# A change to a kernel

A Trainium2 kernel in Tile. Each change is traced through the code before it is run; then its result is given, and at the end why.

## The inputs

From the reference program:

~~~python
kernel_name = 'mk_decoder_preln_d1_seqx_r2_2d5325'
~~~

The reference program's inputs, by name, type and shape:

~~~text
x: float32 [4, 2048, 512]
ctx_1024: float32 [4, 128, 512]
mask_BxS2_bf1: bool [4, 128]
L0_attn_qkv_w: float32 [1536, 512]
L0_attn_qkv_b: float32 [1536]
L0_attn_out_w: float32 [512, 512]
L0_attn_out_b: float32 [512]
L0_xattn_Wq: float32 [512, 512]
L0_xattn_bq: float32 [512]
L0_xattn_Wk: float32 [512, 512]
L0_xattn_bk: float32 [512]
L0_xattn_Wv: float32 [512, 512]
L0_xattn_bv: float32 [512]
L0_xattn_Wo: float32 [512, 512]
L0_xattn_bo: float32 [512]
L0_ffn_Win: float32 [512, 64]
L0_ffn_bin_: float32 [64]
L0_ffn_W1: float32 [64, 16]
L0_ffn_b1: float32 [64, 16]
L0_ffn_W2: float32 [64, 16]
L0_ffn_b2: float32 [64]
L0_ffn_Wout: float32 [64, 512]
L0_ffn_bout: float32 [512]
~~~

## The kernel

This version passes the check below. Parts that the changes do not touch are left out, as marked.

~~~python
# ... lines 1 to 3 stand in the diff
import concourse.tile as tile
from concourse import mybir
from concourse.masks import make_identity
from concourse._compat import with_exitstack
F32 = mybir.dt.float32
F32R = mybir.dt.float32r
AF = mybir.ActivationFunctionType
ALU = mybir.AluOpType
AX = mybir.AxisListType
PSUM = bass.MemoryType.PSUM
DRAM = bass.MemoryType.DRAM
P = 128
EPS = 1e-5
MASKED_BIAS = -10000.0
MASK_FILL = -1e8
@with_exitstack
def decoder_layer(
    ctx: ExitStack,
# ... lines 22 to 37 left out
    win: bass.AP,
    bin_: bass.AP,
    w1: bass.AP,
    b1: bass.AP,
    w2: bass.AP,
    b2: bass.AP,
    wout: bass.AP,
    bout: bass.AP,
    out: bass.AP,
):
    nc = tc.nc
    T, L, E = x.shape
    KV = ctx_t.shape[2]
    M, INNER = w1.shape
    H = 16
    D = E // H
    NC = E // P
    HC = P // D
    NB = L // P
    NT = 4
    N = NT * P
    NU = L // N
    NJ = INNER // 2
    SCALE = 1.0 / math.sqrt(D)
    def pool(where, name, bufs, side="left", **kw):
        return where.enter_context(tc.tile_pool(name=name, bufs=bufs, side=side, reuse_waits="tile", **kw))
    const = ctx.enter_context(tc.tile_pool(name="const", bufs=1))
    dram = ctx.enter_context(tc.tile_pool(name="dram", bufs=1, space=DRAM))
    def move(eng, out, in_):
        out, in_ = (a.bitcast(F32) if a.dtype == F32R else a for a in (out, in_))
        eng.dma_start(out=out, in_=in_)
    def all_partitions(src, n, name, pool, dtype=F32):
# ... lines 70 to 74 left out
        with nc.allow_non_contiguous_dma(reason="a bias, once"):
            nc.gpsimd.dma_start(out=t, in_=src.rearrange("(c p) -> p c", p=P))
        return t
    def column(src):
        return src.rearrange("(m o) -> m o", o=1)
    def split3_parts(ps, lh, ll, rh, rl, n):
        for c in range(n):
            nc.tensor.matmul(ps, lh(c), rh(c), start=(c == 0), stop=False)
            nc.tensor.matmul(ps, lh(c), rl(c), start=False, stop=False)
            nc.tensor.matmul(ps, ll(c), rh(c), start=False, stop=(c == n - 1))
            yield
    def split3(*args):
        for _ in split3_parts(*args):
            pass
    ident = const.tile([P, P], F32, name="ident")
    make_identity(nc, ident)
    neg_half = const.tile([P, NT], F32, name="neg_half")
# ... lines 92 to 94 left out
    wo_d = [dram.tile([P, NC, E], F32, name=f"wo_d{i}") for i in range(2)]
    win_d = [dram.tile([P, NC, 2 * M], F32, name=f"win_d{i}") for i in range(2)]
    wout_d = [dram.tile([P, E], F32, name=f"wout_d{i}") for i in range(2)]
    units = [(t, u) for t in range(T) for u in range(NU)]
    NN = len(units)
    x1b = [dram.tile([P, NT, E], F32, name=f"x1b_{n}") for n in range(NN)]
    q_d = [dram.tile([2, E, N], F32, name=f"q_d{n}") for n in range(NN)]
    a_d = [dram.tile([P, NC, N], F32, name=f"a_d{n}") for n in range(NN)]
# ... lines 103 to 105 left out
    bias_d = dram.tile([P, E], F32, name="bias_d")
    def layernorm(xt, pool):
        n = len(xt)
        stats = pool.tile([P, n, 6], F32, name="stats")
        mv = pool.tile([P, n, 2], F32, name="mv")
        rstd = pool.tile([P, n], F32, name="rstd")
        shift = pool.tile([P, n], F32, name="shift")
        for i in range(n):
            nc.vector.bn_stats(stats[:, i, :], xt[i])
            nc.vector.bn_aggr(mv[:, i, :], stats[:, i, :])
        nc.vector.tensor_scalar(rstd, mv[:, :, 1], EPS, None, ALU.add)
        nc.gpsimd.tensor_tensor(rstd, rstd, neg_half[:, 0:n], ALU.pow)
        nc.vector.scalar_tensor_tensor(shift, mv[:, :, 0], -1.0, rstd, ALU.mult, ALU.mult)
        return rstd, shift
    def normalised(xt, i, rstd, shift, pool):
        xn = pool.tile([P, E], F32, name="xn")
        nc.scalar.activation(
            xn, xt, AF.Identity, bias=shift[:, i : i + 1], scale=rstd[:, i : i + 1]
        )
        return xn
    def transposed(dh, dl, src, pool, name):
        ps = pool.tile([P, NC, P], F32, name=name)
        for c in range(NC):
            nc.tensor.transpose(ps[:, c, :], src[:, c * P : (c + 1) * P], ident)
        nc.scalar.copy(dh, ps)
        nc.vector.tensor_tensor(dl, ps, dh, ALU.subtract)
    def front(tiles, i, dst, pool, ps_pool, name, count=2):
        rstd, shift = layernorm(tiles[i : i + count], pool)
        xns = [normalised(tiles[i + k], k, rstd, shift, pool) for k in range(count)]
        yield
        for k in range(count):
            cols = slice((i + k) * P, (i + k + 1) * P)
            transposed(dst[0][:, :, cols], dst[1][:, :, cols], xns[k], ps_pool, name)
            yield
    def pair(pool, name):
        return (
            pool.tile([P, NC, N], F32R, name=name + "h"),
            pool.tile([P, NC, N], F32R, name=name + "l"),
        )
    def exhaust(g):
        for _ in g:
            pass
    qctx = ctx.enter_context(ExitStack())
    order = sorted(range(NN), key=lambda n: units[n][1])
    fronts = []
    loaded = {}
    qp = {}
    def first_front():
        qp["four"] = pool(qctx, "fourq", 4, "right")
        qp["two"] = pool(qctx, "twoq", 2, "right")
        qp["xp"] = pool(qctx, "xpq", 8, "right")
        qp["tr"] = pool(qctx, "ps_trq", 2, "right", space=PSUM)
        qp["mm"] = pool(qctx, "ps_mmq", 3, "right", space=PSUM)
        wts = pool(qctx, "wtsq", 1, "right")
        qp["wq"] = [wts.tile([P, NC, E], F32R, name=f"wq{i}") for i in range(2)]
        unit_load(order[0])
        unit_load(order[1])
        for dst, src in zip(qp["wq"], wq_d):
            move(nc.scalar, out=dst, in_=src)
        qp["bq"] = per_feature(bq, "bq_sb", wts)
        nc.vector.tensor_scalar(qp["bq"], qp["bq"], SCALE, None, ALU.mult)
    def unit_load(n):
        t, u = units[n]
        tiles = loaded[n] = []
        for i in range(NT):
            xt = qp["xp"].tile([P, E], F32, name="xt")
            nc.sync.dma_start(out=xt, in_=x1[u * NT + i][t])
            tiles.append(xt)
    def unit_front(n):
        dst = pair(qp["two"], "x")
        exhaust(front(loaded[n], 0, dst, qp["four"], qp["tr"], "tr", NT))
        return dst
    def unit_queries(n, xt):
        xh, xl = xt
        wqh, wql = qp["wq"]
        bq_sb = qp["bq"]
# ... lines 182 to 188 stand in the diff
                lambda c: xh[:, c, :],
                lambda c: xl[:, c, :],
                NC,
            )
            q = qp["four"].tile([P, 2, N], F32R, name="q")
            nc.scalar.activation(q[:, 0, :], ps, AF.Identity, bias=bq_sb[:, f : f + 1])
            nc.vector.scalar_tensor_tensor(
                q[:, 1, :], ps, bq_sb[:, f : f + 1], q[:, 0, :], ALU.add, ALU.subtract
            )
            move(nc.sync, out=q_d[n][:, fs, :].rearrange("r p n -> p r n"), in_=q)
    with ExitStack() as actx:
        xp = pool(actx, "xp", 11)
        late = pool(actx, "late", 1)
        late2 = pool(actx, "late2", 2)
        stage = pool(actx, "stage", 2)
        ps_tra = pool(actx, "ps_tra", 1, space=PSUM)
        ps_o = pool(actx, "ps_o", 2, space=PSUM)
        ectx = actx.enter_context(ExitStack())
        one = pool(ectx, "one", 1)
        two = pool(ectx, "two", 2)
        three = pool(ectx, "three", 3)
        wts = pool(ectx, "wts", 1)
        ps_tr = pool(ectx, "ps_tr", 1, space=PSUM)
        ps_a = pool(ectx, "ps_a", 3, space=PSUM)
        ps_mm = pool(ectx, "ps_mm", 1, space=PSUM)
        def split_weight(src, dh, dl, scale=1.0, use=None, rows=P, n=E):
            st = stage.tile([P, n], F32, name=f"st{n}")
            nc.sync.dma_start(out=st[:rows], in_=src)
            if scale == 1.0:
                nc.scalar.copy(dh, st)
                nc.gpsimd.tensor_tensor(dl, st, dh, ALU.subtract)
            else:
                nc.scalar.mul(dh, st, scale)
                nc.vector.scalar_tensor_tensor(dl, st, scale, dh, ALU.mult, ALU.subtract)
            if use is not None:
                use(st)
        def load(b, ts=range(T)):
            xs = state.setdefault(b, dict(x=[]))["x"]
            for t in ts:
                xt = xp.tile([P, E], F32, name="xt")
                nc.sync.dma_start(out=xt, in_=x[t, b * P : (b + 1) * P, :])
                xs.append(xt)
        def split_raw(dh, dl, raw, eng, scale=1.0):
            if scale == 1.0:
                nc.scalar.copy(dh, raw)
                eng.tensor_tensor(dl, raw, dh, ALU.subtract)
            else:
                nc.scalar.mul(dh, raw, scale)
                nc.vector.scalar_tensor_tensor(dl, raw, scale, dh, ALU.mult, ALU.subtract)
        state = {}
        load(0, (0,))
        wh = wts.tile([P, NC, 3 * E], F32R, name="wh")
        wl = wts.tile([P, NC, 3 * E], F32R, name="wl")
        woh = late.tile([P, NC, E], F32R, name="woh")
        wol = late.tile([P, NC, E], F32R, name="wol")
        raws = [late2.tile([P, 6, E], F32, name="v") for _ in range(2)]
        for i in range(3):
            for c in range(NC):
                cols = slice(i * E, (i + 1) * E)
                half, slot = divmod(i * NC + c, 6)
# ... lines 249 to 282 left out
        def statistics(b, ts=range(T)):
            s = state[b]
            rstd, shift = layernorm([s["x"][t] for t in ts], two)
            for k, t in enumerate(ts):
                s["ln", t] = (k, rstd, shift)
        def features(b, t):
            s = state[b]
            xn = normalised(s["x"][t], *s["ln", t], two)
            xh = three.tile([P, NC, P], F32R, name="xh")
            xl = three.tile([P, NC, P], F32R, name="xl")
            transposed(xh, xl, xn, ps_tr, "trx")
            s[t] = (xh, xl)
        def scores(b, t):
# ... lines 296 to 303 left out
            xh, xl = s[t]
            q = two.tile([P, E], F32, name="q")
            for i, dst in enumerate((q, k[:, t, :], v[:, (0, 1, 3, 4)[t], :])):
                ps = ps_a.tile([P, E], F32, name="mma")
                cols = slice(i * E, (i + 1) * E)
# ... lines 309 to 338 left out
        def softmax(b):
            sc = state[b]["sc"]
            mx = two.tile([P, T, H], F32, name="mx")
# ... lines 342 to 348 left out
        def attend(b, t):
            s = state[b]
            v, sc, xt = s["v"], s["sc"], s["x"][t]
# ... lines 352 to 362 left out
            at = late2.tile([P, 1, E], F32, name="at")
            if t < 2:
                eng = nc.gpsimd
# ... lines 366 to 370 left out
            else:
                eng = nc.vector
# ... lines 373 to 378 left out
            ah = late2.tile([P, NC, P], F32R, name="ah")
            al = late2.tile([P, NC, P], F32R, name="al")
# ... lines 381 to 395 left out
        def prepare_b(step):
            if step == 1:
                for c in range(NC):
                    h = stage.tile([P, E], F32R, name="sth")
                    lo = stage.tile([P, E], F32R, name="stl")
# ... lines 401 to 403 left out
            elif step == 0:
                def to_dram(c, st):
                    h = stage.tile([P, E], F32R, name="sth")
                    lo = stage.tile([P, E], F32R, name="stl")
# ... lines 408 to 413 left out
            elif step == 2:
# ... lines 415 to 420 left out
                lo = stage.tile([P, NC, 2 * M], F32R, name="stl")
# ... lines 422 to 429 left out
                lo = stage.tile([P, E], F32R, name="stl")
# ... lines 431 to 440 left out
                b = two.tile([P, E], F32, name="xn")
# ... lines 442 to 444 left out
            elif step == 3:
# ... lines 446 to 454 left out
                lo = stage.tile([P, T * KV], F32R, name="stl")
# ... lines 456 to 463 left out
            elif 4 <= step < 4 + NC:
# ... lines 465 to 473 left out
                kf = stage.tile([P, T * KV], F32, name="st512")
                nc.vector.scalar_tensor_tensor(kf, ps, bk_sb[:, f : f + 1], valid, ALU.add, ALU.mult)
                h = stage.tile([P, T * KV], F32R, name="sth")
                lo = stage.tile([P, T * KV], F32R, name="stl")
                nc.vector.tensor_copy(h, kf)
                nc.gpsimd.tensor_tensor(lo, kf, h, ALU.subtract)
                move(
                    nc.sync,
                    out=kt_d[0][:, f * P : (f + 1) * P, :].rearrange("t p k -> p t k"),
                    in_=h.rearrange("p (t k) -> p t k", t=T),
                )
                move(
                    nc.sync,
                    out=kt_d[1][:, f * P : (f + 1) * P, :].rearrange("t p k -> p t k"),
                    in_=lo.rearrange("p (t k) -> p t k", t=T),
                )
            elif 4 + NC <= step < 4 + 2 * NC:
                f = step - 4 - NC
                ct = state["ctx"][0]
# ... lines 493 to 496 left out
                ps = ps_mm.tile([P, T, P], F32, name="mm")
                for t in range(T):
                    for c in range(NC):
                        nc.tensor.matmul(
                            ps[:, t, :],
                            ct[:, c, t * KV : (t + 1) * KV],
# ... lines 503 to 506 left out
                vf = stage.tile([P, T, P], F32, name="st512")
                nc.scalar.copy(vf, ps)
# ... lines 509 to 512 left out
        for b in range(NB):
            if b + 1 < NB:
                load(b + 1)
            for t in range(T):
                if t + 1 < T:
                    features(b, t + 1)
                elif b + 1 < NB:
                    features(b + 1, 0)
                scores(b, t)
                if t == 1 and b + 1 < NB:
                    statistics(b + 1)
                if b > 0:
                    attend(b - 1, (t + 2) % T)
            softmax(b)
            prepare_b(b)
        ectx.close()
        first_front()
        for t in range(T):
            attend(NB - 1, (t + 2) % T)
# ... lines 532 to 543 stand in the diff
        k_s = keys[t] = cross.tile([3 * D + 4, H, KV], F32R, name="k_s", bufs=2)
        cols = slice(t * KV, (t + 1) * KV)
        for i, src in enumerate((kt_d[0], kt_d[0], kt_d[1])):
            move(nc.sync, out=k_s[i * D : (i + 1) * D], in_=src[t].rearrange("(d h) k -> d h k", h=H))
        move(nc.sync, out=k_s[3 * D :], in_=kx_d[:, cols].unsqueeze(1).to_broadcast([4, H, KV]))
    def fetch_queries(e):
        n, g = divmod(e, 2)
        q_s = qs[e % NQ]
        by_d = q_d[n].rearrange("r (d h) n -> (r d) h n", h=H)[:, g * HH : (g + 1) * HH]
        move(nc.sync, out=q_s[0 : 2 * D], in_=by_d)
        move(nc.sync, out=q_s[2 * D : 3 * D], in_=by_d[0:D])
    def prepare_cross(step):
        if step < NQ:
            move(
                nc.sync,
                out=qs[step][3 * D : 3 * D + 2],
                in_=kx_d[2:4].unsqueeze(1).to_broadcast([2, HH, T * KV]),
            )
        elif step == NQ:
            nc.sync.dma_start(out=v_s, in_=v_d)
            fetch_keys(0)
            nc.gpsimd.memset(sel, 0.0)
            nc.gpsimd.memset(sel[:, 0, :], 1.0)
            nc.gpsimd.memset(sel[:, 0, 1:NC], 0.0)
            for f in range(1, NC):
# ... lines 569 to 633 stand in the diff
            for j in range(HH):
                st = ps_st.tile([P, N], F32, name="st")
                nc.tensor.matmul(st, key(e, j, 3 * D + 4), q[:, j, :], start=True, stop=True)
                pt = eight.tile([P, N], F32, name="pt")
                nc.scalar.activation(pt, st, AF.Exp)
                pts.append(pt)
                yield
        def weighted(e, k):
            n, g = divmod(e, 2)
            f = 2 * g + k
            t = units[n][0]
            s = US[n]
            if f == 0:
                s["pa"] = tail3.tile([P, NC, N], F32, name="pa")
            pav = ps_1.tile([P, N], F32, name="pav")
            for j in range(HC):
                h = f * HC + j
                nc.tensor.matmul(
                    pav[j * D : (j + 1) * D, :],
                    v_s[:, t, h * D : (h + 1) * D],
                    HS[e]["pt"][k * HC + j],
# ... lines 655 to 657 left out
            yield
            nc.scalar.copy(s["pa"][:, f, :], pav)
        def sums(e, k):
            n, g = divmod(e, 2)
            f = 2 * g + k
            s = US[n]
            if f == 0:
                s["sum"] = ps_1.tile([P, N], F32, name="psum")
            for j in range(HC):
                nc.tensor.matmul(
                    s["sum"][j * D : (j + 1) * D, :],
                    sel[:, f, :],
                    HS[e]["pt"][k * HC + j],
                    start=(f == 0),
                    stop=(f == NC - 1),
                )
            yield
            if f == NC - 1:
                rs = tail1.tile([P, N], F32, name="rs")
                nc.scalar.copy(rs, s["sum"])
# ... lines 678 to 703 stand in the diff
            if r == 0 and 0 <= n < NN:
# ... lines 705 to 718 stand in the diff
            now = maxima(step) if step < last else none
            then = exponentials(old) if 0 <= old < last else none
            maxs = send_maxima(step - 1) if 0 < step <= last else none
            av1, sum1 = ((weighted(old - 1, 1), sums(old - 1, 1)) if 0 < old <= last else (none, none))
            av0, sum0 = ((weighted(old, 0), sums(old, 0)) if 0 <= old < last else (none, none))
            turns = {
                0: (maxs,),
                1: (av1, maxs),
                2: (av1,),
                3: (sum1,),
                4: (sum1,),
                5: (av0,),
                6: (av0,),
                7: (sum0,),
            }
            for k in range(HH):
                next(now, None)
# ... lines 736 to 887 stand in the diff
    from concourse.bass_utils import run_bass_kernel_spmd
    def as_is(name):
        return np.ascontiguousarray(inputs[name])
    def flipped(name):
        return np.ascontiguousarray(np.transpose(np.asarray(inputs[name])))
    def by_d(a):
        a = np.asarray(a)
        lead = a.shape[:-1]
        return np.ascontiguousarray(np.swapaxes(a.reshape(*lead, 16, 32), -1, -2).reshape(*lead, 512))
    given = {
        "x": as_is("x"),
        "ctx_t": np.ascontiguousarray(np.transpose(np.asarray(inputs["ctx_1024"]), (2, 0, 1))),
        "mask": as_is("mask_BxS2_bf1").view(np.uint8).reshape(-1),
        "qkv_wt": flipped("L0_attn_qkv_w"),
# ... lines 902 to 912 left out
        "win": as_is("L0_ffn_Win"),
        "bin_": as_is("L0_ffn_bin_"),
        "w1": as_is("L0_ffn_W1"),
        "b1": as_is("L0_ffn_b1"),
        "w2": as_is("L0_ffn_W2"),
        "b2": as_is("L0_ffn_b2"),
        "wout": as_is("L0_ffn_Wout"),
# ... lines 920 to 922 left out
    arrays, args = {}, []
    for name, a in given.items():
        arrays[f"in_{name}"] = a
        args.append(
            nc.dram_tensor(f"in_{name}", a.shape, mybir.dt.from_np(a.dtype), kind="ExternalInput").ap()
        )
    shape = given["x"].shape
    args.append(nc.dram_tensor("out_0", shape, F32, kind="ExternalOutput").ap())
    with tile.TileContext(nc, schedule_with_timeline_sim=True) as tc:
        decoder_layer(tc, *args)
    r = run_bass_kernel_spmd(nc, [arrays], core_ids=[0])
    return r.results[0]["out_0"]
~~~

## The check

Each version is built for the chip and then run in the instruction-level simulator with its race detector on. The run must end, and the outputs must be finite and agree with the reference within bounds. A version can fail by a data race, a semaphore race, a deadlock, NaN or inf, wrong values, a read of memory that it has not written, or a refusal by the build. The simulator fills memory that was never written with NaN and refuses most reads of bytes that still belong to an earlier tile. Tile gives a tile its slot at its first write; tiles of one tag take their slots in the order in which the code first writes them, while other ready work may be reordered; a deadlock over slots is found when the kernel is built.

## Change 1, to the kernel above

~~~diff
--- before.py
+++ after.py
@@ -1,3 +1,4 @@
+import itertools
 import math
 from contextlib import ExitStack
 import concourse.bass as bass
@@ -182,7 +183,7 @@
         for f in range(NC):
             fs = slice(f * P, (f + 1) * P)
             ps = qp["mm"].tile([P, N], F32, name="mm")
-            split3(
+            yield from split3_parts(
                 ps,
                 lambda c: wqh[:, c, fs],
                 lambda c: wql[:, c, fs],
@@ -532,12 +533,13 @@
             if t == 1:
                 fronts.append(unit_front(order[0]))
     cctx = ctx.enter_context(ExitStack())
+    vals = pool(ctx, "vals", 1)
     cross = pool(cctx, "cross", 1)
     HH = H // 2
     NQ = 5
     US = [dict() for _ in units]
-    v_s = cross.tile([KV, T, E], F32, name="v_s")
-    sel = cross.tile([P, NC, D], F32, name="sel")
+    v_s = vals.tile([KV, T, E], F32, name="v_s")
+    sel = vals.tile([P, NC, D], F32, name="sel")
     qs = [cross.tile([3 * D + 4, HH, N], F32R, name=f"qs{i}") for i in range(NQ)]
     keys = {}
     def fetch_keys(t):
@@ -569,65 +571,237 @@
                 nc.gpsimd.memset(sel[:, f, f : f + 1], 1.0)
         else:
             fetch_queries(step - NQ - 1)
+    small = pool(cctx, "small", 2)
+    pctx = ctx.enter_context(ExitStack())
+    ps_s = pool(pctx, "ps_s", 2, space=PSUM)
+    ps_t = pool(pctx, "ps_t", 1, space=PSUM)
+    last = NN * 2
+    HS = [dict() for _ in range(last)]
+    NM = HH * NT
+    def key(e, j, rows):
+        n, g = divmod(e, 2)
+        return keys[units[n][0]][0:rows, g * HH + j, :]
+    def maxima(e):
+        q = qs[e % NQ]
+        mx = HS[e]["mx"] = small.tile([P, HH, NT], F32, name="mx")
+        R = 3 * D + 2
+        for i in range(NT):
+            for j0 in range(0, HH, HC):
+                ps = ps_s.tile([P, HC, KV], F32, name="s")
+                for j in range(HC):
+                    nc.tensor.matmul(
+                        ps[:, j, :],
+                        q[0:R, j0 + j, i * P : (i + 1) * P],
+                        key(e, j0 + j, R),
+                        start=True,
+                        stop=True,
+                    )
+                nc.vector.tensor_reduce(mx[:, j0 : j0 + HC, i], ps, AX.X, ALU.max, negate=True)
+                yield
+    def send_maxima(e):
+        q = qs[e % NQ]
+        mx = HS[e]["mx"].rearrange("p j i -> p (j i)")
+        m2 = small.tile([P, 2, NM], F32R, name="m2")
+        nc.vector.tensor_copy(m2[:, 0, :], mx)
+        nc.vector.tensor_tensor(m2[:, 1, :], mx, m2[:, 0, :], ALU.subtract)
+        yield
+        tr = ps_t.tile([2 * NM, P], F32, name="tr")
+        nc.tensor.transpose(tr, m2.bitcast(F32).rearrange("p r m -> p (r m)"), ident)
+        mt = small.tile([2 * NM, P], F32R, name="mt")
+        nc.scalar.copy(mt, tr)
+        for i in range(2):
+            r = 3 * D + 2 + i
+            move(
+                nc.scalar,
+                out=q[r : r + 1].rearrange("o j (i n) -> o (j i) n", n=P),
+                in_=mt[i * NM : (i + 1) * NM],
+            )
     for i in range(NN):
         if i + 1 < NN:
             fronts.append(unit_front(order[i + 1]))
         if i + 2 < NN:
             unit_load(order[i + 2])
-        unit_queries(order[i], fronts[i])
-        if 0 <= i - (NN - NQ - 3) < NQ + 3:
-            prepare_cross(i - (NN - NQ - 3))
+        parts = unit_queries(order[i], fronts[i])
+        if i + 1 < NN:
+            exhaust(parts)
+        else:
+            then = [maxima(0), send_maxima(0), maxima(1)]
+            for _ in parts:
+                for g in then:
+                    if next(g, parts) is not parts:
+                        break
+            for g in then:
+                exhaust(g)
+        k = i - (NN - 1 - NQ - 5)
+        if 0 <= k < NQ + 5:
+            prepare_cross(k)
     qctx.close()
+    wts = pool(ctx, "wtsm", 1, "right")
+    fetches = []
+    def fetched(src, shape, name, dtype=F32R):
+        t = wts.tile(shape, dtype, name=name)
+        parts = [t] if len(shape) == 2 or shape[2] < E else [t[:, c] for c in range(NC)]
+        srcs = [src] if len(parts) == 1 else [src[:, c] for c in range(NC)]
+        fetches.extend(zip(parts, srcs))
+        return t
+    woh2, wol2 = (fetched(wo_d[i], [P, NC, E], f"wo{i}") for i in range(2))
+    b3_mlp = fetched(bias_d, [P, E], "b3_mlp", F32)
+    winh, winl = (fetched(win_d[i], [P, NC, 2 * M], f"win{i}") for i in range(2))
+    wouth, woutl = (fetched(wout_d[i], [P, E], f"wout{i}") for i in range(2))
+    bin2 = wts.tile([P, 1], F32, name="bin2")
+    w1_sb = wts.tile([P, NJ], F32, name="w1_sb")
+    b1_sb = wts.tile([P, NJ], F32, name="b1_sb")
+    w2_sb = wts.tile([P, NJ], F32, name="w2_sb")
+    def fetch_small():
+        with nc.allow_non_contiguous_dma(reason="small weights, once"):
+            for i in range(2):
+                rows = slice(i * M, (i + 1) * M)
+                js = slice(i * NJ, (i + 1) * NJ)
+                nc.gpsimd.dma_start(out=bin2[rows, :], in_=column(bin_))
+                nc.gpsimd.dma_start(out=w1_sb[rows, :], in_=w1[:, js])
+                nc.gpsimd.dma_start(out=b1_sb[rows, :], in_=b1[:, js])
+                nc.gpsimd.dma_start(out=w2_sb[rows, :], in_=w2[:, js])
+    halves = [pool(ctx, "half0", 1, "right")]
+    def load_unit(n):
+        s = US[n]
+        at = s["at"] = halves[0].tile([P, NC, N], F32, name="at")
+        nc.sync.dma_start(out=at, in_=a_d[n])
+    def load_stream(n, parts=1):
+        s = US[n]
+        x2 = four.tile([P, NT, E], F32, name="x2")
+        for k in range(parts):
+            w = NT // parts
+            nc.sync.dma_start(out=x2[:, k * w : (k + 1) * w], in_=x1b[n][:, k * w : (k + 1) * w])
+        s["x2"] = [x2[:, i, :] for i in range(NT)]
+    def split_unit(n):
+        s = US[n]
+        ah, al = s["a"] = pair(halves[n % 2], "a")
+        for f in range(NC):
+            nc.scalar.copy(ah[:, f, :], s["at"][:, f, :])
+            nc.gpsimd.tensor_tensor(al[:, f, :], s["at"][:, f, :], ah[:, f, :], ALU.subtract)
+    def project(n, i, where=None):
+        s = US[n]
+        ah, al = s["a"]
+        cols = slice(i * P, (i + 1) * P)
+        ps = s["pp", i] = ps_tr.tile([P, E], F32, name="tr") if where else ps_p.tile([P, E], F32, name="pp")
+        yield from split3_parts(
+            ps,
+            lambda c: ah[:, c, cols],
+            lambda c: al[:, c, cols],
+            lambda c: woh2[:, c, :],
+            lambda c: wol2[:, c, :],
+            NC,
+        )
+    def add(n, i, between=None):
+        s = US[n]
+        xt = s["x2"][i]
+        if i == 0:
+            s["stats"] = two.tile([P, NT, 6], F32, name="stats")
+            s["mv"] = two.tile([P, NT, 2], F32, name="mv")
+        nc.vector.tensor_tensor(xt, s["pp", i], xt, ALU.add)
+        if between is not None:
+            between()
+        nc.vector.bn_stats(s["stats"][:, i, :], xt)
+        nc.vector.bn_aggr(s["mv"][:, i, :], s["stats"][:, i, :])
+    def scales(n, i, k):
+        s = US[n]
+        s["rstd", i] = two.tile([P, NT], F32, name="rstd", bufs=4)
+        rstd = s["rstd", i][:, 0:k]
+        nc.vector.tensor_scalar(rstd, s["mv"][:, i : i + k, 1], EPS, None, ALU.add)
+        nc.gpsimd.tensor_tensor(rstd, rstd, neg_half[:, 0:k], ALU.pow)
+    def shifts(n, i, k):
+        s = US[n]
+        shift = two.tile([P, NT], F32, name="shift", bufs=4)
+        rstd = s["rstd", i]
+        nc.vector.scalar_tensor_tensor(
+            shift[:, 0:k], s["mv"][:, i : i + k, 0], -1.0, rstd[:, 0:k], ALU.mult, ALU.mult
+        )
+        for j in range(k):
+            s["ln", i + j] = (j, rstd, shift)
+    def normalise(n, i):
+        s = US[n]
+        s["xn", i] = normalised(s["x2"][i], *s["ln", i], four)
+    def add_bias(n, i):
+        xt = US[n]["x2"][i]
+        nc.gpsimd.tensor_tensor(xt, xt, b3_mlp, ALU.add)
+    def turn(n, i):
+        s = US[n]
+        if i == 0:
+            s["x3"] = pair(two, "x3")
+        s["tr", i] = ps_tr.tile([P, NC, P], F32, name="tr")
+        for c in range(NC):
+            nc.tensor.transpose(s["tr", i][:, c, :], s["xn", i][:, c * P : (c + 1) * P], ident)
+    def turned_high(n, i):
+        s = US[n]
+        nc.scalar.copy(s["x3"][0][:, :, i * P : (i + 1) * P], s["tr", i])
+    def turned_low(n, i):
+        s = US[n]
+        xh, xl = (a[:, :, i * P : (i + 1) * P] for a in s["x3"])
+        nc.vector.tensor_tensor(xl, s["tr", i], xh, ALU.subtract)
+    def mlp(n, cols=slice(0, N)):
+        s = US[n]
+        xh, xl = s["x3"]
+        w = cols.stop - cols.start
+        ps = ps_m.tile([P, N], F32, name="pm")
+        split3(
+            ps[:, 0:w],
+            lambda c: winh[:, c, :],
+            lambda c: winl[:, c, :],
+            lambda c: xh[:, c, cols],
+            lambda c: xl[:, c, cols],
+            NC,
+        )
+        s["sv"] = two.tile([P, N], F32, name="sv")
+        nc.scalar.activation(s["sv"][:, 0:w], ps[:, 0:w], AF.Identity, bias=bin2)
+        if "g" not in s:
+            s["g"] = two.tile([P, N], F32, name="g")
+    def relu(n, j, cols=slice(0, N)):
+        s = US[n]
+        k = slice(j, j + 1)
+        w = cols.stop - cols.start
+        s["h", j] = four.tile([P, N], F32, name="h", bufs=6)[:, 0:w]
+        nc.scalar.activation(
+            s["h", j], s["sv"][:, 0:w], AF.Relu, bias=b1_sb[:, k], scale=w1_sb[:, k]
+        )
+    def gather(n, j, cols=slice(0, N)):
+        s = US[n]
+        h, g = s["h", j], s["g"][:, cols]
+        k = slice(j, j + 1)
+        if j == 0:
+            nc.vector.tensor_scalar(g, h, w2_sb[:, k], None, ALU.mult)
+        else:
+            nc.vector.scalar_tensor_tensor(g, h, w2_sb[:, k], g, ALU.mult, ALU.add)
+    def split_gathered(n, cols=slice(0, N), eng=nc.gpsimd):
+        s = US[n]
+        if "gh" not in s:
+            s["gh"] = two.tile([P, N], F32R, name="gh", bufs=1)
+            s["gl"] = two.tile([P, N], F32R, name="gl", bufs=1)
+        if eng is nc.vector:
+            eng.tensor_copy(s["gh"][:, cols], s["g"][:, cols])
+        else:
+            nc.scalar.copy(s["gh"][:, cols], s["g"][:, cols])
+        eng.tensor_tensor(s["gl"][:, cols], s["g"][:, cols], s["gh"][:, cols], ALU.subtract)
+    def mlp_out(n, i):
+        s = US[n]
+        gh, gl = s["gh"], s["gl"]
+        cols = slice(i * P, (i + 1) * P)
+        ps = s["po", i] = ps_o.tile([P, E], F32, name="po")
+        split3(ps, lambda c: gh[:, cols], lambda c: gl[:, cols], lambda c: wouth, lambda c: woutl, 1)
+    def finish(n, i):
+        t, u = units[n]
+        s = US[n]
+        xt = s["x2"][i]
+        nc.vector.tensor_tensor(xt, s["po", i], xt, ALU.add)
+        r0 = u * N + i * P
+        nc.sync.dma_start(out=out[t, r0 : r0 + P, :], in_=xt)
     drot = ctx.enter_context(tc.tile_pool(name="drot", bufs=3, space=DRAM))
     tail1 = pool(ctx, "tail1", 1, "right")
     tail3 = pool(ctx, "tail3", 3, "right")
     with ExitStack() as bctx:
-        eight = pool(bctx, "eightx", 8)
-        two = pool(bctx, "twox", 2)
-        ps_s = pool(bctx, "ps_s", 2, space=PSUM)
-        ps_st = pool(bctx, "ps_st", 3, space=PSUM)
-        ps_1 = pool(bctx, "ps_1", 1, space=PSUM)
-        last = NN * 2
-        HS = [dict() for _ in range(last)]
-        NM = HH * NT
-        def key(e, j, rows):
-            n, g = divmod(e, 2)
-            return keys[units[n][0]][0:rows, g * HH + j, :]
-        def maxima(e):
-            q = qs[e % NQ]
-            mx = HS[e]["mx"] = two.tile([P, HH, NT], F32, name="mx")
-            R = 3 * D + 2
-            for i in range(NT):
-                for j0 in range(0, HH, HC):
-                    ps = ps_s.tile([P, HC, KV], F32, name="s")
-                    for j in range(HC):
-                        nc.tensor.matmul(
-                            ps[:, j, :],
-                            q[0:R, j0 + j, i * P : (i + 1) * P],
-                            key(e, j0 + j, R),
-                            start=True,
-                            stop=True,
-                        )
-                    nc.vector.tensor_reduce(mx[:, j0 : j0 + HC, i], ps, AX.X, ALU.max, negate=True)
-                    yield
-        def send_maxima(e):
-            q = qs[e % NQ]
-            mx = HS[e]["mx"].rearrange("p j i -> p (j i)")
-            m2 = two.tile([P, 2, NM], F32R, name="m2")
-            nc.vector.tensor_copy(m2[:, 0, :], mx)
-            nc.vector.tensor_tensor(m2[:, 1, :], mx, m2[:, 0, :], ALU.subtract)
-            yield
-            tr = ps_1.tile([2 * NM, P], F32, name="tr")
-            nc.tensor.transpose(tr, m2.bitcast(F32).rearrange("p r m -> p (r m)"), ident)
-            mt = two.tile([2 * NM, P], F32R, name="mt")
-            nc.scalar.copy(mt, tr)
-            for i in range(2):
-                r = 3 * D + 2 + i
-                move(
-                    nc.scalar,
-                    out=q[r : r + 1].rearrange("o j (i n) -> o (j i) n", n=P),
-                    in_=mt[i * NM : (i + 1) * NM],
-                )
+        eight = pool(bctx, "eightx", 8, "right")
+        ps_1 = pool(bctx, "ps_1", 1, "right", space=PSUM)
+        stctx = bctx.enter_context(ExitStack())
+        ps_st = pool(stctx, "ps_st", 3, "right", space=PSUM)
         def exponentials(e):
             q = qs[e % NQ]
             pts = HS[e]["pt"] = []
@@ -678,26 +852,28 @@
                 s["s_d"] = drot.tile([HC, NC, N], F32, name="s_d")
                 for j in range(HC):
                     nc.scalar.dma_start(out=s["s_d"][j], in_=rs[j * D : j * D + NC, :])
-        def inverse(n):
+        def inverse(n, eng=nc.gpsimd):
             s = US[n]
             r = s["r"] = tail1.tile([P, H * N // P], F32, name="r", bufs=2)
-            nc.gpsimd.dma_start(out=r, in_=s["s_d"].rearrange("j f (a b) -> (j f a) b", b=H * N // P))
-        def send_inverse(n):
+            eng.dma_start(out=r, in_=s["s_d"].rearrange("j f (a b) -> (j f a) b", b=H * N // P))
+        def send_inverse(n, eng=nc.gpsimd):
             s = US[n]
             nc.vector.reciprocal(s["r"], s["r"])
             s["r_d"] = drot.tile([HC, NC, N], F32, name="r_d")
-            nc.gpsimd.dma_start(out=s["r_d"].rearrange("j f (a b) -> (j f a) b", b=H * N // P), in_=s["r"])
-        def divide(n):
+            eng.dma_start(out=s["r_d"].rearrange("j f (a b) -> (j f a) b", b=H * N // P), in_=s["r"])
+        def spread(n, eng=nc.gpsimd):
             s = US[n]
-            rb = tail1.tile([P, NC, N], F32, name="rb")
+            rb = s["rb"] = tail1.tile([P, NC, N], F32, name="rb")
             for j in range(HC):
-                nc.gpsimd.dma_start(
+                eng.dma_start(
                     out=rb[j * D : (j + 1) * D], in_=s["r_d"][j : j + 1].to_broadcast([D, NC, N])
                 )
-            for f in range(NC):
-                nc.gpsimd.tensor_tensor(s["pa"][:, f, :], s["pa"][:, f, :], rb[:, f, :], ALU.mult)
-        def store(n):
-            nc.gpsimd.dma_start(out=a_d[n], in_=US[n]["pa"])
+        def divide(n, fs=range(NC)):
+            s = US[n]
+            for f in fs:
+                nc.gpsimd.tensor_tensor(s["pa"][:, f, :], s["pa"][:, f, :], s["rb"][:, f, :], ALU.mult)
+        def store(n, eng=nc.gpsimd):
+            eng.dma_start(out=a_d[n], in_=US[n]["pa"])
         LS = 2
         def divisions(step, ahead, do):
             n, r = divmod(step - ahead - LS - 2, 2)
@@ -705,14 +881,25 @@
                 do(n)
         bctx.enter_context(
             tc.manual_schedule(
-                engines={mybir.EngineType.PE, mybir.EngineType.DVE, mybir.EngineType.Activation}
+                engines={
+                    mybir.EngineType.PE,
+                    mybir.EngineType.DVE,
+                    mybir.EngineType.Activation,
+                    mybir.EngineType.SP,
+                }
             )
         )
-        for step in range(last + LS + 1):
+        for step in range(2, last + LS + 1):
             if step + 2 < last:
                 fetch_queries(step + 2)
-            divisions(step, 2, divide)
-            divisions(step, 2, store)
+            if step == 8:
+                fetch_small()
+            elif step > 8 and fetches:
+                move(nc.sync, *fetches.pop(0))
+            if step < last + LS:
+                divisions(step, 2, spread)
+                divisions(step, 2, divide)
+                divisions(step, 2, store)
             divisions(step, 1, inverse)
             old = step - LS
             none = iter(())
@@ -736,152 +923,246 @@
                 next(then, None)
                 for part in turns[k]:
                     next(part, None)
+                if step == last and k == 2:
+                    pctx.close()
+                    ps_p = pool(ctx, "ps_p", 3, space=PSUM)
+                    filler = itertools.chain(*[project(0, i) for i in range(3)])
+                if step > last or step == last and k > 2:
+                    next(filler, None)
                 if k == 6:
                     divisions(step, 1, send_inverse)
             for part in (now, then, sum0):
                 exhaust(part)
+            if step == 14:
+                load_unit(0)
+            elif step == 18:
+                split_unit(0)
+            elif step == 22:
+                load_unit(1)
+            elif step == last + 1:
+                cctx.close()
+                halves.append(pool(ctx, "half1", 1))
+                four = pool(ctx, "fourm", 4)
+                load_stream(0, NT)
+                split_unit(1)
+                stctx.close()
+                ps_tr = pool(ctx, "ps_trm", 2, space=PSUM)
+                ps_m = pool(ctx, "ps_m", 1, space=PSUM)
+            elif step == last + 2:
+                exhaust(filler)
+                exhaust(project(0, 3, ps_tr))
             t, r = divmod(step, NU * 2)
             if r == LS + 1 and t + 1 < T:
                 fetch_keys(t + 1)
-    cctx.close()
-    wts = pool(ctx, "wtsm", 1, "right")
-    four = pool(ctx, "fourm", 4, "right")
-    first = pool(ctx, "firstm", 2, "right")
-    two = pool(ctx, "twom", 2, "right")
-    ps_p = pool(ctx, "ps_p", 3, space=PSUM)
-    ps_tr = pool(ctx, "ps_trm", 2, space=PSUM)
-    ps_m = pool(ctx, "ps_m", 1, space=PSUM)
-    ps_o = pool(ctx, "ps_om", 2, space=PSUM)
-    def fetched(src, shape, name, dtype=F32R):
-        t = wts.tile(shape, dtype, name=name)
-        move(nc.scalar, out=t, in_=src)
-        return t
-    def load_unit(n):
-        t, u = units[n]
-        s = US[n]
-        at = s["at"] = first.tile([P, NC, N], F32, name="at", bufs=1)
-        nc.sync.dma_start(out=at, in_=a_d[n])
-        x2 = four.tile([P, NT, E], F32, name="x2")
-        nc.sync.dma_start(out=x2, in_=x1b[n])
-        s["x2"] = [x2[:, i, :] for i in range(NT)]
-    def split_unit(n):
-        s = US[n]
-        ah, al = s["a"] = pair(first, "a")
-        for f in range(NC):
-            nc.scalar.copy(ah[:, f, :], s["at"][:, f, :])
-            eng = nc.vector if n == 0 else nc.gpsimd
-            eng.tensor_tensor(al[:, f, :], s["at"][:, f, :], ah[:, f, :], ALU.subtract)
-    def project(n, i):
-        s = US[n]
-        ah, al = s["a"]
-        cols = slice(i * P, (i + 1) * P)
-        ps = ps_p.tile([P, E], F32, name="pp")
-        split3(
-            ps,
-            lambda c: ah[:, c, cols],
-            lambda c: al[:, c, cols],
-            lambda c: woh2[:, c, :],
-            lambda c: wol2[:, c, :],
-            NC,
+    two = pool(ctx, "twom", 2)
+    ps_o = pool(ctx, "ps_om", 2, "right", space=PSUM)
+    ctx.enter_context(
+        tc.manual_schedule(
+            engines={
+                mybir.EngineType.PE,
+                mybir.EngineType.DVE,
+                mybir.EngineType.Activation,
+                mybir.EngineType.Pool,
+                mybir.EngineType.SP,
+            }
         )
-        xt = s["x2"][i]
-        nc.vector.tensor_tensor(xt, ps, xt, ALU.add)
-    def normalise(n):
-        s = US[n]
-        rstd, shift = layernorm(s["x2"], two)
-        s["xn"] = [normalised(s["x2"][i], i, rstd, shift, four) for i in range(NT)]
+    )
+    def at(k, do, *args):
+        if 0 <= k < NN:
+            return do(k, *args)
+    def some(g, k):
+        if g is not None:
+            for _ in range(k):
+                next(g, None)
+    for n in range(NN - 1):
+        def proj(i):
+            if 0 < n < NN:
+                exhaust(project(n, i))
+        def add_gather(i, k, j):
+            def between():
+                at(k, gather, j)
+            if n < NN:
+                add(n, i, between)
+            else:
+                between()
+        k, o = n - 1, n - 2
+        at(n + 1, load_stream)
+        proj(0)
+        add_gather(0, o, 4)
+        at(k, normalise, 0)
+        at(k, normalise, 1)
+        proj(1)
+        at(k, turn, 0)
+        at(k, turned_high, 0)
+        at(k, normalise, 2)
+        at(k, turned_low, 0)
+        at(o, gather, 5)
+        third = project(n, 2) if 0 < n < NN else None
+        fourth = project(n, 3) if 0 < n < NN else None
+        some(third, 1)
+        at(k, turn, 1)
+        at(k, turned_high, 1)
+        at(k, normalise, 3)
+        some(third, 1)
+        at(o, gather, 6)
+        at(k, turned_low, 1)
+        at(o, gather, 7)
+        at(k, turn, 2)
+        at(k, turned_high, 2)
+        at(o, split_gathered)
+        some(third, 3)
+        at(k, turned_low, 2)
+        at(k, turn, 3)
+        at(k, turned_high, 3)
+        at(k, turned_low, 3)
+        some(fourth, 2)
+        at(n, add, 1)
+        at(n, add, 2)
+        if n > 0:
+            at(n + 1, split_unit)
+        at(n + 2, load_unit)
+        at(k, mlp)
+        for j in range(NJ):
+            at(k, relu, j)
+        for i in range(2):
+            at(o, mlp_out, i)
+            at(o, finish, i)
+        some(fourth, 1)
+        at(o, mlp_out, 2)
+        at(o, finish, 2)
+        some(fourth, 2)
+        at(o, mlp_out, 3)
+        at(k, gather, 0)
+        add_gather(3, k, 1)
+        at(n, scales, 0, NT)
+        at(o, finish, 3)
         for i in range(NT):
-            nc.gpsimd.tensor_tensor(s["x2"][i], s["x2"][i], b3_mlp, ALU.add)
-        s["x3"] = pair(two, "x3")
-    def turn(n, i):
-        s = US[n]
-        cols = slice(i * P, (i + 1) * P)
-        xh, xl = s["x3"]
-        transposed(xh[:, :, cols], xl[:, :, cols], s["xn"][i], ps_tr, "tr")
-    def mlp(n):
-        s = US[n]
-        xh, xl = s["x3"]
-        ps = ps_m.tile([P, N], F32, name="pm")
-        split3(
-            ps,
-            lambda c: winh[:, c, :],
-            lambda c: winl[:, c, :],
-            lambda c: xh[:, c, :],
-            lambda c: xl[:, c, :],
-            NC,
-        )
-        sv = two.tile([P, N], F32, name="sv")
-        nc.scalar.activation(sv, ps, AF.Identity, bias=bin2)
-        g = two.tile([P, N], F32, name="g")
-        for j in range(NJ):
-            w = slice(j, j + 1)
-            h = four.tile([P, N], F32, name="h", bufs=3)
-            nc.scalar.activation(h, sv, AF.Relu, bias=b1_sb[:, w], scale=w1_sb[:, w])
-            if j == 0:
-                nc.vector.tensor_scalar(g, h, w2_sb[:, w], None, ALU.mult)
-            else:
-                nc.vector.scalar_tensor_tensor(g, h, w2_sb[:, w], g, ALU.mult, ALU.add)
-        gh = two.tile([P, N], F32R, name="gh")
-        gl = two.tile([P, N], F32R, name="gl")
-        nc.scalar.copy(gh, g)
-        nc.gpsimd.tensor_tensor(gl, g, gh, ALU.subtract)
-        s["g"] = (gh, gl)
-    def mlp_out(n, i):
-        t, u = units[n]
-        s = US[n]
-        gh, gl = s["g"]
-        cols = slice(i * P, (i + 1) * P)
-        ps = ps_o.tile([P, E], F32, name="po")
-        split3(ps, lambda c: gh[:, cols], lambda c: gl[:, cols], lambda c: wouth, lambda c: woutl, 1)
-        xt = s["x2"][i]
-        nc.vector.tensor_tensor(xt, ps, xt, ALU.add)
-        r0 = u * N + i * P
-        nc.sync.dma_start(out=out[t, r0 : r0 + P, :], in_=xt)
-    woh2, wol2 = (fetched(wo_d[i], [P, NC, E], f"wo{i}") for i in range(2))
-    load_unit(0)
-    b3_mlp = fetched(bias_d, [P, E], "b3_mlp", F32)
-    winh, winl = (fetched(win_d[i], [P, NC, 2 * M], f"win{i}") for i in range(2))
-    wouth, woutl = (fetched(wout_d[i], [P, E], f"wout{i}") for i in range(2))
-    bin2 = wts.tile([P, 1], F32, name="bin2")
-    w1_sb = wts.tile([P, NJ], F32, name="w1_sb")
-    b1_sb = wts.tile([P, NJ], F32, name="b1_sb")
-    w2_sb = wts.tile([P, NJ], F32, name="w2_sb")
-    with nc.allow_non_contiguous_dma(reason="small weights, once"):
-        for i in range(2):
-            rows = slice(i * M, (i + 1) * M)
-            js = slice(i * NJ, (i + 1) * NJ)
-            nc.gpsimd.dma_start(out=bin2[rows, :], in_=column(bin_))
-            nc.gpsimd.dma_start(out=w1_sb[rows, :], in_=w1[:, js])
-            nc.gpsimd.dma_start(out=b1_sb[rows, :], in_=b1[:, js])
-            nc.gpsimd.dma_start(out=w2_sb[rows, :], in_=w2[:, js])
-    split_unit(0)
-    load_unit(1)
-    for step in range(last + LS + 1, last + LS + 5):
-        divisions(step, 2, divide)
-        divisions(step, 2, store)
-        divisions(step, 1, inverse)
-        divisions(step, 1, send_inverse)
-    for n in range(NN + 2):
-        def at(k, do, *args):
-            if 0 <= k < NN:
-                do(k, *args)
-        if n > 0:
-            at(n + 1, load_unit)
-        at(n + 1, split_unit)
-        at(n, project, 0)
-        at(n - 1, turn, 0)
-        at(n - 2, mlp_out, 0)
-        at(n - 1, turn, 1)
-        at(n - 2, mlp_out, 1)
-        at(n, project, 1)
-        at(n - 1, turn, 2)
-        at(n - 2, mlp_out, 2)
-        at(n - 1, turn, 3)
-        at(n - 2, mlp_out, 3)
-        at(n, project, 2)
-        at(n - 1, mlp)
-        at(n, project, 3)
-        at(n, normalise)
+            at(k, add_bias, i)
+        at(k, gather, 2)
+        at(n, shifts, 0, NT)
+        at(k, gather, 3)
+        if n == 0:
+            spread(NN - 2, nc.sync)
+            inverse(NN - 1, nc.sync)
+        elif n == 1:
+            divide(NN - 2, range(0, 2))
+            send_inverse(NN - 1, nc.sync)
+        elif n == 2:
+            divide(NN - 2, range(2, NC))
+            store(NN - 2, nc.sync)
+            spread(NN - 1, nc.sync)
+        elif n == 3:
+            divide(NN - 1, range(0, 2))
+        elif n == 4:
+            divide(NN - 1, range(2, NC))
+            store(NN - 1, nc.sync)
+    n, k, o = NN - 1, NN - 2, NN - 3
+    lo, hi = slice(0, N // 2), slice(N // 2, N)
+    third, fourth = project(n, 2), project(n, 3)
+    exhaust(project(n, 0))
+    add_gather(0, o, 4)
+    normalise(k, 0)
+    normalise(k, 1)
+    exhaust(project(n, 1))
+    turn(k, 0)
+    turned_high(k, 0)
+    normalise(k, 2)
+    turned_low(k, 0)
+    gather(o, 5)
+    some(third, 1)
+    turn(k, 1)
+    turned_high(k, 1)
+    normalise(k, 3)
+    some(third, 1)
+    gather(o, 6)
+    turned_low(k, 1)
+    gather(o, 7)
+    turn(k, 2)
+    turned_high(k, 2)
+    split_gathered(o)
+    some(third, 3)
+    turned_low(k, 2)
+    turn(k, 3)
+    turned_high(k, 3)
+    turned_low(k, 3)
+    add(n, 1)
+    scales(n, 0, 2)
+    some(fourth, 2)
+    add(n, 2)
+    shifts(n, 0, 2)
+    normalise(n, 0)
+    normalise(n, 1)
+    for i in range(NT):
+        add_bias(k, i)
+    mlp(k)
+    relu(k, 0)
+    for i in range(2):
+        mlp_out(o, i)
+        finish(o, i)
+    some(fourth, 1)
+    mlp_out(o, 2)
+    finish(o, 2)
+    turn(n, 0)
+    turn(n, 1)
+    turned_high(n, 0)
+    turned_high(n, 1)
+    some(fourth, 2)
+    mlp_out(o, 3)
+    for j in range(1, 6):
+        relu(k, j)
+    gather(k, 0)
+    turned_low(n, 0)
+    turned_low(n, 1)
+    add(n, 3, lambda: gather(k, 1))
+    scales(n, 2, 2)
+    finish(o, 3)
+    gather(k, 2)
+    shifts(n, 2, 2)
+    mlp(n, lo)
+    normalise(n, 2)
+    normalise(n, 3)
+    relu(k, 6)
+    turn(n, 2)
+    turn(n, 3)
+    turned_high(n, 2)
+    turned_high(n, 3)
+    relu(k, 7)
+    gather(k, 3)
+    gather(k, 4)
+    turned_low(n, 2)
+    turned_low(n, 3)
+    for j in range(5, NJ):
+        gather(k, j)
+    for j in range(2):
+        relu(n, j, lo)
+    split_gathered(k)
+    for j in range(2, NJ):
+        relu(n, j, lo)
+    mlp(n, hi)
+    for i in range(NT):
+        add_bias(n, i)
+        mlp_out(k, i)
+    for j in range(NJ):
+        gather(n, j, lo)
+        if j % 2:
+            finish(k, j // 2)
+    for j in range(4):
+        relu(n, j, hi)
+    split_gathered(n, lo)
+    for j in range(4, NJ):
+        relu(n, j, hi)
+    for j in range(NJ):
+        gather(n, j, hi)
+        if j == 4:
+            mlp_out(n, 0)
+            finish(n, 0)
+        elif j == 6:
+            mlp_out(n, 1)
+            finish(n, 1)
+    split_gathered(n, hi, nc.vector)
+    for i in range(2, 4):
+        mlp_out(n, i)
+        finish(n, i)
 def kernel(**inputs):
     import numpy as np
     import concourse.bacc as bacc
~~~

### Trace

1. The diff, hunk by hunk.
 - `import itertools`: for `filler`.
 - `unit_queries` becomes a generator (`yield from split3_parts`), on tag `mm` of `ps_mmq`.
 - `v_s` and `sel` move from `cross` to `vals`.
 - `maxima` and `send_maxima` move to pools `small`, `ps_s` and `ps_t`. The last query unit interleaves `maxima(0)`, `send_maxima(0)`, `maxima(1)`. `prepare_cross` starts earlier and runs NQ+5 steps.
 - Tail weights go to `wtsm`, fetched one piece per step. Tail functions are split up, on pools `half0`, `half1`, `fourm`, `twom`.
 - `eightx`, `ps_1` and `ps_st` move to the right side. `divide` is split into `spread` and `divide`.
 - The main loop starts at step 2, SP joins the manual order, and units 0 and 1 are prefetched. `pctx`, `cctx` and `stctx` close inside the loop.
 - The tail is a hand-ordered loop over five engines with a written-out last iteration.

2. Constants. `(0, 1, 3, 4)[t]` gives T=4, and E=512, H=16, D=32 give NC=4, HC=4, HH=8. `st512` holds T*KV, so KV=128. 2M=128, and `gather(o, 7)` as the last gather gives NJ=8. Twelve `prepare_b` steps and N=512 suggest NB=16, hence NU=4, NN=16, last=32.

3. k = i-5, so i=5..9 write the constant rows 96:98, i=10 fetches `v_s` and keys 0 and fills `sel` by memset, and i=11..14 run `fetch_queries(0..3)`. Those read `q_d[0]` and `q_d[1]`. `order` is 0,4,8,12,1,..., so they were written at i=0 and i=4. Step 2 fetches e=4. No e is missed.

4. The interleave at i=15: `parts` yields 4*4=16 times. Trips 1 to 8 advance `maxima(0)`. Trip 9 finds it ended, since `next` returns `parts`, and advances `send_maxima(0)`. Trip 10 ends that and enters `maxima(1)`. After trip 16 `maxima(1)` has had seven yields, and `exhaust` supplies the eighth. Step 2 then runs `maxima(2)`, `send_maxima(1)`, `exponentials(0)`. The sequence joins up.

5. PSUM banks. Query stage: `ps_trq` 2 + `ps_mmq` 3 + `ps_s` 2 + `ps_t` 1 = 8. Main: `ps_s` 2, `ps_t` 1, `ps_st` 3, `ps_1` 2 (`pav`, `psum`) = 8. At step 32, k=2, `pctx` closes. `send_maxima(31)` took its two turns at k=0 and k=1, and `maxima(31)` ended at step 31, so `ps_p` 3 replaces three. After step 33 `ps_st` closes, its last user being `exponentials(31)`, and `ps_trm` 2 + `ps_m` 1 enter. `ps_om` 2 replaces `ps_1`. It is eight throughout.

6. SBUF in the main loop, in bytes per partition.
 - Left: `vals` 8192+512=8704; `cross` 5*16384+2*8192=98304; `small` 256+512+1024=1792. Sum 108800.
 - Right: `wtsm` 16384+2048+4096+4096+128=26752; `half0` 24576; `tail1` 2048+512+8192=10752; `tail3` 24576; `eightx` 16384. Sum 103040.
 - `const` shows `ident` 512 and `neg_half` about 32.
 
 The total is 212384. The Trainium skill's SBUF page puts trn2 at about 208 KiB usable, which leaves a few hundred bytes. Lines 92 to 94 are hidden; a further const tile there could matter, but none is visible. It fits on the printed lines.

7. SBUF in the tail: `half1` 16384, `fourm` 32768+8192+12288=53248, `twom` 32768+8192+4096+about 512=45568; with `const` and `vals`, left is 124448. Right without `eightx` is 86656. The sum is 211104, which fits. Closures are last-in first-out per side: `small` and `cross` leave before `half1` enters.

8. Does closing `cctx` after step 33 drop live data? `exponentials(31)` ran in step 33. Step 34 has `weighted(31,1)` and `sums(31,1)`, which read `v_s` and `sel`, now in `vals`, and unit 0's last projection, which reads from `half0` and `wtsm`. This closes.

9. Weights: `wo` gives 8 pieces, bias 1, win 2, wout 2, so 13; steps 9 to 21 pop all of them. `fetch_small` at step 8 fills both row halves of its four tiles. `filler` has 12 yields; 5 nexts at step 32 and 8 at step 33 finish it. It reads unit 0's pair from step 18, whose `a_d[0]` was stored at step 6.

10. Division tail: the loop handles `spread`/`store` up to n=13 (step 32), while `inverse(14)` and `send_inverse(14)` fall in step 33. The tail does spread 14, inverse 15 at n=0; half of divide 14, send_inverse 15 at n=1; the rest of 14, store, spread 15 at n=2; divide 15 at n=3 and 4. `rb` has one slot, and `spread(15)` follows the last reader of 14. `load_unit(14)` comes at n=12 and `load_unit(15)` at n=13, after the stores.

11. Slot cycle on `h`, six slots for eight `relu` calls? `relu(k,6)` on Activation waits for `gather(k,0)`, written later on DVE. Before it on DVE stand `finish(o,0..2)`, which need PE `mlp_out` and earlier `split_gathered`; none needs an Activation instruction after `relu(k,6)`. `relu(k,7)` needs `gather(k,1)`, behind the add of `pp` 3, which is PE work. No cycle.

12. The written-out end: `relu(n,6,lo)` needs `gather(n,0,lo)`, whose only input is `relu(n,0,lo)`. `mlp_out(k,2)` needs `finish(k,0)`, which follows `gather(n,1,lo)` and `mlp_out(k,0)`; PE reaches that after `mlp(n,hi)`, whose `pm` slot was freed by the lo `sv` activation. `split_gathered(n,lo)` waits for the single `gh` slot, freed by `mlp_out(k,3)`, already ahead on PE. `relu(n,6,hi)` and `relu(n,7,hi)` wait for gathers hi 0 and 1, first on DVE. It all drains.

13. Other rotations. `x2`: load n+1 takes the slot of n-3, finished at iteration n-1. `at`: unit n+2 follows `split_unit(n+1)`. `pp`: (n,3) takes (n,0)'s slot after `add` 0. `tr`: `turn(n,2)` follows `turned_low(n,0)`. `third` and `fourth` each get 5 nexts for 4 yields.

14. Values: `scales(n,2,2)` fills `rstd` columns 0:2 from `mv` 2:4, and `ln` stores j=0,1. `add_bias` follows every `normalise` of its unit and precedes `finish`. Each unit gathers 0..7 in order. Half `g`, `gh` and `gl` columns are written before `mlp_out` reads them. GpSimd additions touch only SBUF.

15. Forecast: no fault follows from the printed lines. The riskiest new access is the six-slot `h` under a fixed order, closed by `at(k, gather, 0)` depending on nothing later on Activation. The remaining doubt is the few hundred bytes of SBUF slack, then a slot cycle. A pass is expected.

Verdict before the run: it passes the check (chance of passing: 75 in 100).

### Result

The version passed the check.

## Why change 1 passed

A near version deadlocked:

~~~text
DeadlockException: Deadlock detected!
Tile sv_16341 (needed by I-16342, InstActivation from kernel.py::755) is waiting for a slot of tag 'sv' (without tag= or offset=, a tile's tag is its name) of pool 'twom' (bufs=1); all of that tag's slots are held by sv_16261.
If the tiles on a line above must be live at the same time, raise bufs= for their tag or give some of them another tag.
  line 1198, in kernel: with tile.TileContext(nc, schedule_with_timeline_sim=True) as tc:
~~~

From that version to this one (the hunks that bear on the fault; 3 others are left out):

~~~diff
--- before.py
+++ after.py
@@ -752,5 +752,5 @@
             NC,
         )
-        s["sv"] = two.tile([P, N], F32, name="sv", bufs=1)
+        s["sv"] = two.tile([P, N], F32, name="sv")
         nc.scalar.activation(s["sv"][:, 0:w], ps[:, 0:w], AF.Identity, bias=bin2)
         if "g" not in s:
@@ -760,5 +760,5 @@
         k = slice(j, j + 1)
         w = cols.stop - cols.start
-        s["h", j] = four.tile([P, N], F32, name="h", bufs=7)[:, 0:w]
+        s["h", j] = four.tile([P, N], F32, name="h", bufs=6)[:, 0:w]
         nc.scalar.activation(
             s["h", j], s["sv"][:, 0:w], AF.Relu, bias=b1_sb[:, k], scale=w1_sb[:, k]
@@ -1101,33 +1103,39 @@
     mlp_out(o, 2)
     finish(o, 2)
-    some(fourth, 2)
     turn(n, 0)
-    mlp_out(o, 3)
     turn(n, 1)
     turned_high(n, 0)
+    turned_high(n, 1)
+    some(fourth, 2)
+    mlp_out(o, 3)
+    for j in range(1, 6):
+        relu(k, j)
     gather(k, 0)
+    turned_low(n, 0)
+    turned_low(n, 1)
     add(n, 3, lambda: gather(k, 1))
     scales(n, 2, 2)
     finish(o, 3)
-    relu(k, 3)
-    turned_high(n, 1)
-    turned_low(n, 0)
-    turned_low(n, 1)
+    gather(k, 2)
     shifts(n, 2, 2)
     mlp(n, lo)
     normalise(n, 2)
     normalise(n, 3)
-    for j in range(4, NJ):
-        relu(k, j)
-    for j in range(2, NJ):
-        gather(k, j)
+    relu(k, 6)
     turn(n, 2)
     turn(n, 3)
     turned_high(n, 2)
     turned_high(n, 3)
+    relu(k, 7)
+    gather(k, 3)
+    gather(k, 4)
     turned_low(n, 2)
     turned_low(n, 3)
+    for j in range(5, NJ):
+        gather(k, j)
+    for j in range(2):
+        relu(n, j, lo)
     split_gathered(k)
-    for j in range(NJ):
+    for j in range(2, NJ):
         relu(n, j, lo)
     mlp(n, hi)
~~~

The narrowest place is `sv` in the written-out end. `mlp(n, lo)` has Activation write a new `sv`, while `relu(k, 6)` and `relu(k, 7)`, later on that manually ordered engine, still read the previous unit's `sv`. What keeps it right is `two.tile([P, N], F32, name="sv")`, which takes the two buffers of `pool(ctx, "twom", 2)`. The third tile, from `mlp(n, hi)`, takes the slot of unit k, and all eight of that unit's relus stand ahead of it on Activation.

The near version gave `sv` `bufs=1` and placed `mlp(n, lo)` ahead of `relu(k, 4)` to `relu(k, 7)`. The message names an `InstActivation` at line 755, the `sv` activation in `mlp`, waiting for the single slot of tag `sv`. Likely the holder `sv_16261` is unit k's tile and the waiter is the lo half's; the message gives no unit. The activation would wait for readers queued behind it.

The rule, from the message and the code: a tile needs a free slot at its first write, and readers placed later on the same in-order engine cannot free it. The second slot costs 2048 bytes, and `h` going from 7 to 6 buffers returns 2048. Whether the reordered relus alone would have built with one slot is not run, but two relus still follow `mlp(n, lo)`.

On a chip. No chip run of this version is shown, and a pass in the simulator leaves that open.

The trace in hindsight. The forecast was right. Steps 11 and 12 decided it, walking the slot cycles of `h`, `gh`, `po` and `pm`, but neither walks `sv`, the tag that broke next door; step 7 only counts its two slots in a byte sum. Step 12 is false in "whose only input is `relu(n,0,lo)`": that gather also reads `w2_sb`, filled at step 8, so the conclusion stands. The byte sums recount to 212384 and 211104. Step 6 rested on left-out lines 92 to 94 and step 2 guessed NB=16; the pass settles that the space fits.

To carry over. When a hand-ordered tail lets one unit's first write of a tile precede the previous unit's last reads on the same engine, count that tag's slots as well as those of the tags that visibly rotate.
